# A change to a kernel

A Trainium2 kernel in raw Bass. Each change is traced through the code before it is run; then its result is given, and at the end why.

## The inputs

From the reference program:

~~~python
kernel_name = 'mk_perceiver_d4_seqx_r4_02ad7a'
~~~

The reference program's inputs, by name, type and shape:

~~~text
x: float32 [16, 64, 256]
ctx_1024: float32 [16, 256, 256]
mask_BxS2_bf1: bool [16, 256]
mask_BxS2_bk0: bool [16, 256]
L0_xattn_wq_w: float32 [256, 256]
L0_xattn_wq_b: float32 [256]
L0_xattn_wk_w: float32 [256, 256]
L0_xattn_wk_b: float32 [256]
L0_xattn_wv_w: float32 [256, 256]
L0_xattn_wv_b: float32 [256]
L0_xattn_wo_w: float32 [256, 256]
L0_xattn_wo_b: float32 [256]
L0_attn_W_q: float32 [256, 256]
L0_attn_W_k: float32 [256, 256]
L0_attn_W_v: float32 [256, 256]
L0_attn_W_o: float32 [256, 256]
L0_attn_beta_param: float32 [16]
L0_ffn_Wq: float32 [256, 256]
L0_ffn_bq: float32 [256]
L0_ffn_Wk: float32 [256, 256]
L0_ffn_bk: float32 [256]
L0_ffn_Wv: float32 [256, 256]
L0_ffn_bv: float32 [256]
L0_ffn_Wp: float32 [256, 256]
L0_ffn_bp: float32 [256]
L0_ffn_Wr: float32 [15, 256]
L0_ffn_br: float32 [15]
L0_ffn_Ws: float32 [2, 256]
L0_ffn_bs: float32 [2]
L0_ffn_temperature: float32 [16, 1, 1]
L0_ffn_query_embedding: float32 [16, 1, 16]
L1_xattn_ln_gamma: float32 [256]
L1_xattn_ln_beta: float32 [256]
L1_xattn_w_q: float32 [256, 1024]
L1_xattn_w_kv: float32 [256, 2048]
L1_xattn_w_out: float32 [1024, 256]
L1_xattn_b_out: float32 [256]
L1_xattn_gate: float32 [1]
L1_attn_in_proj_w: float32 [512, 256]
L1_attn_conv_w: float32 [256, 2]
L1_attn_conv_b: float32 [256]
L1_attn_x_proj_w: float32 [96, 256]
L1_attn_dt_proj_w: float32 [256, 64]
L1_attn_dt_proj_b: float32 [256]
L1_attn_A_log: float32 [256, 16]
L1_attn_Dp: float32 [256]
L1_attn_out_proj_w: float32 [256, 256]
L1_attn_mnorm_g: float32 [256]
L1_attn_mnorm_b: float32 [256]
L1_attn_n1_g: float32 [256]
L1_attn_n1_b: float32 [256]
L1_attn_n2_g: float32 [256]
L1_attn_n2_b: float32 [256]
L1_attn_n3_g: float32 [256]
L1_attn_n3_b: float32 [256]
L1_attn_ffn_w1: float32 [1024, 256]
L1_attn_ffn_w2: float32 [256, 1024]
L1_attn_fe_w: float32 [256, 256]
L1_attn_fe_b: float32 [256]
L1_ffn_W1: float32 [1024, 256]
L1_ffn_b1: float32 [1024]
L1_ffn_W2: float32 [256, 1024]
L1_ffn_b2: float32 [256]
L2_xattn_Wq: float32 [256, 256]
L2_xattn_bq: float32 [256]
L2_xattn_Wk: float32 [256, 256]
L2_xattn_bk: float32 [256]
L2_xattn_Wv: float32 [256, 256]
L2_xattn_bv: float32 [256]
L2_xattn_Wo: float32 [256, 256]
L2_xattn_bo: float32 [256]
L2_attn_Wq: float32 [256, 256]
L2_attn_Wk: float32 [256, 256]
L2_attn_Wv: float32 [256, 256]
L2_attn_Wb: float32 [256, 4]
L2_attn_conv_q_w: float32 [256, 4]
L2_attn_conv_k_w: float32 [256, 4]
L2_attn_conv_v_w: float32 [256, 4]
L2_attn_ms_w3: float32 [256, 3]
L2_attn_ms_w15: float32 [256, 15]
L2_attn_ms_w31: float32 [256, 31]
L2_attn_kernel_mix_w: float32 [192, 64]
L2_attn_channel_mixer_w: float32 [256, 256]
L2_attn_fusion_w1: float32 [268, 512]
L2_attn_fusion_b1: float32 [512]
L2_attn_fusion_w2: float32 [512, 12]
L2_attn_fusion_b2: float32 [12]
L2_attn_o_norm_w: float32 [64]
L2_attn_Wo: float32 [256, 256]
L2_ffn_prototypes: float32 [32, 256]
L2_ffn_B: float32 [32, 16, 256]
L2_ffn_A: float32 [32, 256, 16]
L2_ffn_bias: float32 [32, 256]
L2_ffn_temp: float32 []
L3_xattn_rms_scale: float32 [256]
L3_xattn_q_w: float32 [4, 256, 64]
L3_xattn_kv_w: float32 [2, 1, 256, 64]
L3_xattn_out_w: float32 [4, 64, 256]
L3_attn_W_in: float32 [256, 512]
L3_attn_conv_w: float32 [512, 1, 4]
L3_attn_conv_b: float32 [512]
L3_attn_W_x: float32 [512, 48]
L3_attn_W_dt: float32 [16, 512]
L3_attn_b_dt: float32 [512]
L3_attn_A_log: float32 [512, 16]
L3_attn_D: float32 [512]
L3_attn_W_out: float32 [512, 256]
L3_ffn_w_up: float32 [1024, 256]
L3_ffn_w_down: float32 [256, 1024]
~~~

## The kernel

This version passes the check below. Parts that the changes do not touch are left out, as marked.

~~~python
from contextlib import ExitStack
from itertools import zip_longest
import numpy as np
import concourse.bass as bass
from concourse import mybir
F32 = mybir.dt.float32
BF16 = mybir.dt.bfloat16
U8 = mybir.dt.uint8
ALU = mybir.AluOpType
ACT = mybir.ActivationFunctionType
AX_X = mybir.AxisListType.X
P = 128
BATCH, SEQ, D = 16, 64, 256
TOKENS = BATCH * SEQ
TILES = TOKENS // P
PER_TILE = P // SEQ
CTX = 256
CTX_TILE = PER_TILE * CTX
CHUNKS = D // P
BANK = 512
LN_EPS = 1e-5
NEG = float(np.finfo(np.float32).min)
WMAX = (7552, 8464)
LAYERS = [0, 1, 2, 3, 4, 5, 6, 7, 8, 9, 10, 11]
class Core:
# ... lines 26 to 31 stand in the diff
        self.xnT = self.sb(ctx, "xn_feat", [P, CHUNKS, TOKENS])
        self.ctxT = self.sb(ctx, "ctx_feat", [P, CHUNKS, BATCH * CTX])
        self.ident = self.sb(ctx, "ident", [P, P])
        self.hmask16 = self.sb(ctx, "hmask16", [P, 8])
        self.fold = self.sb(ctx, "fold", [P, SEQ])
# ... lines 37 to 40 left out
        self.weights = [self.sb(ctx, f"weights{i}", [P, WMAX[i]]) for i in range(2)]
        self.banks = ctx.enter_context(nc.psum_tensor("banks", [P, 8, BANK], F32))
    def sb(self, ctx, name, shape, dt=F32):
# ... lines 44 to 50 stand in the diff
        names = sorted(self.used)
        self.used = set()
        with self.nc.Block() as block:
            @block.sync
            def _(sp):
                for name in names:
                    sp.sem_clear(self.sems[name])
def linker(eng, sem, start=0):
    count = [start]
    def link(ins):
        count[0] += 1
        ins.then_inc(sem, 1)
        eng.wait_ge(sem, count[0])
    return link
def normalize(k, src=None, turn=True, scale=None, shift=None):
    src = k.x if src is None else src
    nc = k.nc
    with nc.Block() as block:
        @block.vector
        def _(dve):
            link = linker(dve, k.sem("dve_step"))
# ... lines 72 to 80 left out
            for h in range(2):
# ... lines 82 to 84 left out
                for t in range(4 * h, 4 * h + 4):
                    nc.vector.tensor_scalar(k.xn[:, t, :], src[:, t, :], k.meanvar[:, t, 0:1], k.rstd[:, t:t + 1],
                                            ALU.subtract, ALU.mult).then_inc(k.sem("xn_ready"), 1)
        @block.scalar
        def _(act):
# ... lines 90 to 93 left out
            for h in range(TILES // 4 if turn else 0):
                for c in range(CHUNKS):
                    act.wait_ge(k.sem("xnT_in_psum"), CHUNKS * h + c + 1)
                    out, raw = k.xnT[:, c, h * BANK:(h + 1) * BANK], k.banks[:, CHUNKS * h + c, :]
# ... lines 98 to 112 left out
def project(k, jobs, src=None, chunks=CHUNKS, tokens=TOKENS, then=None):
    nc = k.nc
    src = k.xnT if src is None else src
# ... lines 116 to 138 left out
            def _(dve):
                for n, (j, h) in enumerate(halves):
                    dve.wait_ge(k.sem("product_used"), n + 1)
                    then(jobs[j][2][:, h * BANK:(h + 1) * BANK])
# ... lines 143 to 152 left out
                nc.scalar.activation(e, e, ACT.Exp, scale=-1.0).then_inc(k.sem("exp_ready"), 1)
# ... lines 154 to 157 left out
        def _(pool):
            for n, (x, e, low) in enumerate(parts):
                pool.wait_ge(k.sem("rounded_ready"), n + 1)
                nc.gpsimd.tensor_tensor(low, e, low, ALU.subtract).then_inc(k.sem("low_ready"), 1)
# ... lines 162 to 164 left out
                dve.wait_ge(k.sem("exp_ready"), n + 1)
# ... lines 166 to 174 left out
    def __init__(self, k, ctx, keys, qchunks, kchunks, vfeat, head, pairs, scale, unroll, jobs, copied=False, topk=False, gated=False,
                 split=False):
        self.keys, self.qchunks, self.kchunks, self.head, self.scale = keys, qchunks, kchunks, head, scale
        self.vfeat, self.copied, self.topk, self.unroll, self.split = vfeat, copied, topk, unroll, split
# ... lines 179 to 187 left out
        self.rows = 2 * head
# ... lines 189 to 192 left out
        self.at = [[] for _ in range(n + self.fold_lag + 3)]
# ... lines 194 to 216 left out
        self.q_heads = k.sb(ctx, "q_heads", [P, bufs, qchunks, self.seqs, P // head * SEQ])
        self.kT = k.sb(ctx, "kT", [P, bufs, kchunks, self.seqs * keys]) if kchunks else None
        self.v = k.sb(ctx, "v", [P, bufs, self.seqs * self.kparts, vfeat])
        self.moving = k.sb(ctx, "unit_rows", [P, bufs, CHUNKS, self.seqs * keys])
        self.probs = k.sb(ctx, "probs", [P, 2, 4, keys])
        self.probsT = k.sb(ctx, "probsT", [P, 2, self.kparts, BANK])
        self.own = k.sb(ctx, "own_out", [P, 2, 4 * self.rows])
        self.factor = k.sb(ctx, "own_factor", [P, n, 4, 2])
        self.oT = k.sb(ctx, "oT", [P, min(2, unroll), qchunks, P])
        self.rowmax = k.sb(ctx, "rowmax", [P, n, 4])
        self.rowsum = k.sb(ctx, "rowsum", [P, n, 4])
        self.sum = k.sb(ctx, "branch", [P, D])
        self.keys_of = None
        self.oT_scale = self.oT_bias = None
    def score(self, k, g):
        flat = k.banks[:, 2 * (g % 2):2 * (g % 2) + 2, :].rearrange("p b n -> p (b n)")
        return flat[:, 0:4 * self.keys].rearrange("p (i n) -> p i n", i=4)
# ... lines 234 to 244 left out
    def bank(self, k, kind, j, i, h):
        return k.banks[:, self.bank_of(self.order.index((kind, j, i, h))), :]
    def wait_job(self, k, eng, kind, j, i, h):
        eng.wait_ge(k.sem("job_ready"), self.order.index((kind, j, i, h)) + 1)
# ... lines 249 to 254 left out
        before = [m for m in range(n) if self.bank_of(m) == self.bank_of(n)]
# ... lines 256 to 261 left out
                eng.wait_ge(k.sem("probsT_ready"), turned)
    def wait_turned_banks(self, k, eng, s):
        for bank in (4, 5):
# ... lines 265 to 287 left out
            pe.wait_ge(k.sem("own_ready"), g + 1)
# ... lines 289 to 299 left out
                pe.wait_ge(k.sem("probsT_ready"), g)
# ... lines 301 to 305 left out
            last.then_inc(k.sem("probs_turned"), 1)
# ... lines 307 to 313 left out
            pe.wait_ge(k.sem("q_heads_ready"), (u * a.seqs + ub) * a.qchunks + max(pair[0] for pair in pairs) + 1)
# ... lines 315 to 317 left out
                pe.wait_ge(k.sem("scores_copied" if a.copied else "exp_ready"), s - 1)
# ... lines 319 to 323 left out
            last.then_inc(k.sem("scores_ready"), 1)
# ... lines 325 to 329 left out
                pe.wait_ge(k.sem("values_ready"), (u + 1) * a.nv)
            pe.wait_ge(k.sem("probsT_ready"), g + 1)
# ... lines 332 to 339 left out
            last.then_inc(k.sem("out_ready"), 1)
# ... lines 341 to 353 left out
                act.wait_ge(k.sem("branch_read"), j - 1)
# ... lines 355 to 364 left out
            act.wait_ge(k.sem("probs_turned"), g + 1)
            if g >= 2:
                act.wait_ge(k.sem("out_ready"), g - 1)
            w = len(a.groups[g][4]) * P
            nc.scalar.copy(a.probsT[0:a.krows, g % 2, :, 0:w], a.turned(k)[0:a.krows, :, 0:w]).then_inc(k.sem("probsT_ready"), 1)
        run(a.slot(s, 2))
        if a.topk and s < n:
            act.wait_ge(k.sem("scores_ready"), s + 1)
            if s >= 2:
                act.wait_ge(k.sem("outside_ready"), s - 1)
            nc.scalar.copy(a.masked[:, s % 2, :, :], a.score(k, s)).then_inc(k.sem("scores_copied"), 1)
        g = s - a.exp_lag
        if 0 <= g < n:
            act.wait_ge(k.sem("rowmax_ready"), g + 1)
            if g >= 2:
                act.wait_ge(k.sem("probs_turned"), g - 1)
# ... lines 381 to 384 left out
            last.then_inc(k.sem("exp_ready"), 1)
        run(a.slot(s, 3))
def attend_dve(k, a, dve, link, job, mask=None):
# ... lines 388 to 402 left out
                dve.wait_ge(k.sem("scores_ready"), g + 1)
                if mask is not None:
                    if g >= 2:
                        dve.wait_ge(k.sem("probs_turned"), g - 1)
# ... lines 407 to 410 left out
                                        ALU.mult).then_inc(k.sem("rowmax_ready"), 1)
# ... lines 412 to 422 left out
            dve.wait_ge(k.sem("out_ready"), g + 1)
# ... lines 424 to 428 left out
                                    ALU.mult).then_inc(k.sem("own_ready"), 1)
# ... lines 430 to 438 left out
                                    m[:, :].unsqueeze(2).broadcast_to([P, n, SEQ]), ALU.mult).then_inc(k.sem("q_heads_ready"), 1)
# ... lines 440 to 446 left out
    rows = seqs * CTX // P
# ... lines 448 to 453 left out
        bank = a.bank(k, kind, j, i, h)
# ... lines 455 to 481 left out
                last = nc.tensor.matmul(bank[:, 0:17], a.oT[:, j % 2, c, :], w["wgate"][:, c, :], start=(c == 0), stop=(c == CHUNKS - 1))
# ... lines 483 to 485 left out
                last = nc.tensor.matmul(bank[:, 0:D], a.oT[:, j % 2, c, :], w["wo"][:, c, :], start=(c == 0), stop=(c == a.qchunks - 1))
# ... lines 487 to 493 left out
        rows, out = P, a.v[:, j % 2, i:i + BANK // width, h * BANK:h * BANK + width]
    else:
        width, rows = D, SEQ
        out = a.v[0:SEQ, j % 2, :, :]
    copy(out, a.bank(k, "v", j, i, h)[0:rows, :].rearrange("p (i w) -> p i w", w=width)).then_inc(k.sem("values_ready"), 1)
def act_jobs(k, a, bk, gate=None, values=False):
# ... lines 500 to 504 left out
                act.wait_ge(k.sem("q_heads_ready"), j * PER_TILE * a.qchunks)
# ... lines 506 to 517 left out
def dve_jobs(k, a, link, t, bo=None, factor=None, gate=None, factor_of=None, values=True):
# ... lines 519 to 531 left out
                nc.vector.tensor_tensor(a.sum[:, :], src, bo, ALU.add).then_inc(k.sem("branch_read"), 1)
                dve.wait_ge(k.sem("branch_read"), j + 1)
# ... lines 534 to 539 left out
                last.then_inc(k.sem("branch_read"), 1)
    return job
def pairs16():
    return [[(fc, fc, fc, 32 * j) for j in range(4)] for fc in range(CHUNKS)]
# ... lines 544 to 549 left out
        def _(sp):
            sp.dma_start(mask8[:, :], k.dram[name]).then_inc(k.sem("mask_loaded"), 16)
            sp.wait_ge(k.sem("mask_loaded"), 16)
    k.clear()
def context_attention(k, w, topk):
    nc = k.nc
    unroll = TILES
    with ExitStack() as ctx:
        a = Attention(k, ctx, CTX, CHUNKS, CHUNKS, D, 16, pairs16(), 0.25, unroll, context_jobs(CHUNKS, D), copied=topk, topk=topk)
        a.oT_bias = w["bv"]
        qT = k.xn[:, :, :].rearrange("p t d -> p (t d)").rearrange("p (c n) -> p c n", c=CHUNKS)
# ... lines 561 to 569 left out
        with nc.Fori(0, TILES // unroll) as t:
# ... lines 571 to 591 left out
                        nc.vector.tensor_scalar(a.rowmax[:, g, :], best[:, :, 0], -a.scale, None, ALU.mult).then_inc(k.sem("rowmax_ready"), 1)
# ... lines 593 to 597 left out
                dve.wait_ge(k.sem("exp_ready"), g + 1)
# ... lines 599 to 603 left out
            with nc.Block() as block:
                @block.gpsimd
                def _(pool):
# ... lines 607 to 616 left out
                    for s in range(len(a.groups) + 1):
# ... lines 618 to 627 left out
                            pool.wait_ge(k.sem("scores_copied"), s + 1)
# ... lines 629 to 635 left out
                        if s >= 1:
                            g = s - 1
                            pool.wait_ge(k.sem("topk_step"), 64 * (g + 1))
                            pool.wait_ge(k.sem("exp_ready"), g + 1)
                            nc.gpsimd.tensor_tensor(work[:, g % 2], a.masked[:, g % 2], work[:, g % 2],
                                                    ALU.subtract).then_inc(k.sem("outside_ready"), 1)
                @block.tensor
                def _(pe):
                    attend_pe(k, a, pe, projections(k, a, w, t, lambda j, c: k.ctxT[:, c, ctx_cols(j)]))
                @block.scalar
                def _(act):
                    attend_act(k, a, act, act_jobs(k, a, w["bk"], values=topk))
                @block.vector
                def _(dve):
                    link = linker(dve, k.sem("dve_step"))
                    best_keys.done = 0
                    attend_dve(k, a, dve, link, dve_jobs(k, a, link, t, w["bo"], values=not topk), best_keys if topk else None)
# ... lines 653 to 658 left out
def self_attention(k, w, a, qT, kT, mask=None, gates=None, factor_of=None, factor=None, bo=None):
    nc = k.nc
    unroll = a.unroll
    with nc.Fori(0, TILES // unroll) as t:
# ... lines 663 to 665 left out
        with nc.Block() as block:
            @block.gpsimd
            def _(pool):
                for j in range(unroll):
                    mask_queries(k, a, pool, j, lambda c, b: qT[:, c, bass.ds((t * unroll + j) * P + b * SEQ, SEQ)])
                    copy_rows(k, a, pool, j, k.xnT[:, :, bass.ds((t * unroll + j) * P, P)])
            @block.tensor
            def _(pe):
                attend_pe(k, a, pe, projections(k, a, w, t, None))
            @block.scalar
            def _(act):
                attend_act(k, a, act, act_jobs(k, a, None, gate=gates and gates[0]))
            @block.vector
            def _(dve):
                link = linker(dve, k.sem("dve_step"))
                jobs = dve_jobs(k, a, link, t, bo=bo, factor=factor,
                                gate=gates and (lambda dve, j: gates[1](dve, link, j)),
# ... lines 683 to 724 stand in the diff
        with nc.Block() as block:
            @block.scalar
            def _(act):
                for c in range(CHUNKS):
                    nc.scalar.activation(sq[:, c, :], qT[:, c, :], ACT.Square).then_inc(k.sem("squares_ready"), 1)
                for n, (c, h) in enumerate(parts):
                    act.wait_ge(k.sem("norm_in_psum"), n + 1)
# ... lines 732 to 778 stand in the diff
    unroll = TILES
    normalize(k, src=k.xn, scale=w["gamma"], shift=w["beta"])
    with ExitStack() as ctx:
        a = Attention(k, ctx, CTX, inner // P, inner // P, inner, 64, pairs64(inner // P, False), 0.125, unroll,
# ... lines 783 to 785 left out
        with nc.Block() as block:
            @block.scalar
            def _(act):
                nc.scalar.activation(opening[:, :], w["gate"], ACT.Tanh)
        with nc.Fori(0, TILES // unroll) as t:
            def ctx_cols(u):
                return bass.ds((t * a.units + u) * CTX, CTX)
            with nc.Block() as block:
                @block.gpsimd
                def _(pool):
                    for u in range(a.units):
                        if u:
                            copy_rows(k, a, pool, u, k.ctxT[:, :, ctx_cols(u)])
                        pool.wait_ge(k.sem("queries_ready"), 2 * (u // PER_TILE + 1))
# ... lines 800 to 803 left out
                def _(pe):
                    attend_pe(k, a, pe, projections(k, a, w, t, lambda u, c: k.ctxT[:, c, ctx_cols(u)],
                                                    lambda j, c: k.xnT[:, c, bass.ds((t * unroll + j) * P, P)]))
                @block.scalar
                def _(act):
                    attend_act(k, a, act, act_jobs(k, a, None))
                @block.vector
                def _(dve):
                    link = linker(dve, k.sem("dve_step"))
                    attend_dve(k, a, dve, link, dve_jobs(k, a, link, t, w["bo"], factor=opening[:, 0:1]))
            k.clear()
BUILDERS |= {1: layer1_attn, 2: layer2_ffn, 3: layer3_xattn}
def layout_attention(g, out):
    a = "L0_attn_"
    later = (np.arange(SEQ)[None, :] > (np.arange(P) % SEQ)[:, None]) * np.float32(NEG)
    out[1] = dict(wq=_mat(g[a + "W_q"].T), wk=_mat(g[a + "W_k"].T), wv=_mat(g[a + "W_v"].T), wo=_mat(g[a + "W_o"].T),
                  beta=_col(np.repeat(g[a + "beta_param"], 16)), causal=later.astype(np.float32))
# ... lines 821 to 827 stand in the diff
    a = "L1_xattn_"
    kv = g[a + "w_kv"]
    out[3] = dict(wq=_mat(g[a + "w_q"]), wk=_mat(kv[:, :1024]), wv=_mat(kv[:, 1024:]), wo=_mat(g[a + "w_out"]),
                  gamma=_col(g[a + "ln_gamma"]), beta=_col(g[a + "ln_beta"]), bo=_row(g[a + "b_out"]), gate=_row(g[a + "gate"]))
def rms_inverse(k, ones, src, squares, inv, chunks, scale_rows):
    nc = k.nc
    with nc.Block() as block:
        @block.gpsimd
        def _(pool):
            for n in range(chunks):
                if n >= 2:
                    pool.wait_ge(k.sem("sumsq_ready"), n - 1)
                cols = src[:, :, n * BANK:(n + 1) * BANK]
                nc.gpsimd.tensor_tensor(squares[:, n % 2, :, :], cols, cols, ALU.mult).then_inc(k.sem("squares_ready"), 1)
        @block.scalar
        def _(act):
            for n in range(chunks):
                act.wait_ge(k.sem("sumsq_ready"), n + 1)
                nc.scalar.activation(inv[:, n * BANK:(n + 1) * BANK], k.banks[:, n % 4, :], ACT.Sqrt, bias=scale_rows["eps"],
                                     scale=1.0 / D).then_inc(k.sem("rms_ready"), 1)
        @block.tensor
        def _(pe):
            for n in range(chunks):
                pe.wait_ge(k.sem("squares_ready"), n + 1)
# ... lines 852 to 857 left out
        def _(dve):
            for n in range(chunks):
                cols = slice(n * BANK, (n + 1) * BANK)
                dve.wait_ge(k.sem("rms_ready"), n + 1)
                nc.vector.reciprocal(inv[:, cols], inv[:, cols]).then_inc(k.sem("inverse_ready"), 1)
# ... lines 863 to 867 left out
def rotate(k, straight, swapped, cos, sin, batch, n):
    nc = k.nc
    with nc.Block() as block:
        @block.gpsimd
        def _(pool):
            for c in range(straight.shape[1]):
                v = swapped[:, c, :].rearrange("p (b q) -> p b q", q=n)
                nc.gpsimd.tensor_tensor(v, v, sin.unsqueeze(1).broadcast_to([P, batch, n]), ALU.mult).then_inc(k.sem("sine_ready"), 1)
# ... lines 876 to 885 left out
def layer9_xattn(k, w):
# ... lines 887 to 889 left out
    with ExitStack() as ctx:
        a = Attention(k, ctx, CTX, CHUNKS, 0, P, 64, pairs64(CHUNKS, True), 0.125, unroll, context_jobs(0, P), copied=True)
        qT = k.xn[:, :, :].rearrange("p t d -> p (t d)").rearrange("p (c n) -> p c n", c=CHUNKS)
        kT = k.sb(ctx, "kT_all", [P, 1, keys_all])
# ... lines 894 to 899 left out
            def _(sp):
                sp.dma_start(mask8[:, :], k.dram["mask_last"]).then_inc(k.sem("mask_loaded"), 16)
                sp.wait_ge(k.sem("mask_loaded"), 16)
            @block.vector
            def _(dve):
                nc.vector.memset(eps[:, :], 1e-6)
                nc.vector.tensor_scalar(gain[:, :], w["rms"], 1.0, None, ALU.add)
# ... lines 907 to 929 left out
                                            ALU.add).then_inc(k.sem("scores_copied"), 1)
                    dve.wait_ge(k.sem("scores_copied"), g + 1)
# ... lines 932 to 941 left out
                            pool.wait_ge(k.sem("scores_copied"), a.per_tile * (j - 1))
# ... lines 943 to 947 left out
                def _(pe):
                    attend_pe(k, a, pe, projections(k, a, w, t, None))
                @block.scalar
                def _(act):
                    attend_act(k, a, act, act_jobs(k, a, None))
                @block.vector
                def _(dve):
                    link = linker(dve, k.sem("dve_step"))
                    attend_dve(k, a, dve, link, dve_jobs(k, a, link, t), mask(link))
# ... lines 957 to 965 left out
    xq, xqT, hq, hqT, ident, x_turned, h_turned = buf
# ... lines 967 to 1006 left out
                link = linker(act, k.sem("act_step"))
# ... lines 1008 to 1022 left out
                link = linker(dve, k.sem("dve_step"))
# ... lines 1024 to 1064 left out
            def _(act):
                nc.scalar.copy(ident[:, :], k.ident[:, :])
            @block.tensor
            def _(pe):
                pe.wait_ge(k.sem("abs_ready"), 1)
                nc.tensor.matmul(k.banks[:, 1, 0:2], w["ones"], tot[:, :], start=True, stop=True).then_inc(k.sem("total_ready"), 1)
# ... lines 1071 to 1106 left out
        def finish(dve, link, t, j):
            nc.vector.scalar_tensor_tensor(work[:, 0:D], k.banks[:, 4, 0:D], sc[:, j % 2, 6:7], w["b2"], ALU.mult, ALU.add).then_inc(k.sem("added"), 1)
            dve.wait_ge(k.sem("added"), j + 1)
            link(nc.vector.tensor_tensor(k.x[:, t, :], k.x[:, t, :], work[:, 0:D], ALU.add))
# ... lines 1111 to 1131 left out
            def _(pe):
                pe.wait_ge(k.sem("abs_ready"), 1)
                nc.tensor.matmul(k.banks[:, 1, 0:2], w["ones"], tot[:, :], start=True, stop=True).then_inc(k.sem("total_ready"), 1)
# ... lines 1135 to 1167 left out
        def finish(dve, link, t, j):
            nc.vector.tensor_tensor(k.x[:, t, :], k.x[:, t, :], k.banks[:, 4, 0:D], ALU.add).then_inc(k.sem("added"), 1)
        two_layers(k, F32, TILES, x_act, x_dve, h_act, lambda *_: None, h_dve, finish, w1, w2,
                   (xq, xqT, hq, hqT, k.ident[:, :], k.banks[:, 5, :], k.banks[:, 0:2, :].rearrange("p b n -> p (b n)")))
PROTOS, RANK = 32, 16
# ... lines 1173 to 1348 left out
STATES = 16
# ... lines 1350 to 1362 left out
        def _(dve):
            link = linker(dve, k.sem("dve_step"))
            for t in range(TILES):
                dve.wait_ge(k.sem("tile_ready"), t + 1)
                evacuate(dve, link, t, k.banks[:, t % 2, 0:D])
# ... lines 1368 to 1390 left out
        def _(act):
            for c, (_, out, _, _, tmp) in enumerate(items):
                act.wait_ge(k.sem("taps_done"), n * (ntaps - 1) + c + 1)
                nc.scalar.activation(out, tmp, ACT.Silu)
# ... lines 1395 to 1414 left out
        def _(act):
            nc.scalar.activation(neg_a[:, :, :], a_log, ACT.Exp).then_inc(k.sem("a_ready"), 1)
        @block.gpsimd
        def _(pool):
            nc.gpsimd.memset(decay[:, :, :], 0.0)
# ... lines 1420 to 1525 left out
        def finish(dve, link, t, psum):
            nc.vector.tensor_tensor(k.x[:, t, :], k.x[:, t, :], psum, ALU.add).then_inc(k.sem("tile_used"), 1)
# ... lines 1528 to 1534 left out
            def _(pool):
                nc.gpsimd.tensor_copy(s[:, :, :], k.xn[:, :, :])
# ... lines 1537 to 1557 left out
                def _(dve):
                    nc.vector.tensor_tensor(u[:, :, :], u[:, :, :], z[:, :, :], ALU.mult)
# ... lines 1560 to 1566 left out
            def _(dve):
                link = linker(dve, k.sem("dve_step"))
                for op, row in ((ALU.mult, w["mg"]), (ALU.add, w["mb"])):
                    link(nc.vector.tensor_tensor(k.xn[:, :, :], k.xn[:, :, :], row.unsqueeze(1).broadcast_to([P, TILES, D]), op))
                nc.vector.tensor_tensor(s[:, :, :], s[:, :, :], k.xn[:, :, :], ALU.add)
# ... lines 1572 to 1601 left out
DH = 4
HD = D // DH
# ... lines 1604 to 1611 left out
        def _(pool):
            nc.gpsimd.memset(eps, 1e-6).then_inc(k.sem("eps_ready"), 1)
            for n, (x, s) in enumerate(parts):
                pool.wait_ge(k.sem("inverse_ready"), n + 1)
                nc.gpsimd.tensor_tensor(x, x, s, ALU.mult)
# ... lines 1617 to 1625 left out
        def _(pe):
            for n, (x, s) in enumerate(parts):
                pe.wait_ge(k.sem("squares_ready"), n + 1)
                nc.tensor.matmul(k.banks[:, n, :], same64, s, start=True, stop=True).then_inc(k.sem("sums_in_psum"), 1)
        @block.vector
        def _(dve):
            for n, (x, s) in enumerate(parts):
                dve.wait_ge(k.sem("norm_ready"), n + 1)
                nc.vector.reciprocal(s, s).then_inc(k.sem("inverse_ready"), 1)
# ... lines 1635 to 1655 left out
                def _(pool):
                    nc.gpsimd.tensor_tensor(kb[:, :, :], kk[:, :, :], vb[:, :, :], ALU.mult).then_inc(k.sem("kb_ready"), 1)
                    pool.wait_ge(k.sem("kb_ready"), 1)
                    nc.gpsimd.tensor_tensor(vb[:, :, :], v[:, :, :], vb[:, :, :], ALU.mult)
# ... lines 1660 to 1707 left out
                def _(act):
                    for n in range(4):
                        act.wait_ge(k.sem("mix_ready"), n + 1)
                        nc.scalar.copy(mixed[:, n // 2, (n % 2) * BANK:(n % 2 + 1) * BANK], k.banks[:, n, :])
# ... lines 1712 to 1723 left out
def delta_tiles(k, ctx, w, sources):
# ... lines 1725 to 1748 left out
    def heads(bank, width):
        return B[:, bank, 0:DH * width].rearrange("p (h n) -> p h n", h=DH)
# ... lines 1751 to 1759 left out
    with nc.Fori(0, TILES // unroll) as t:
        def cols(j):
            return bass.ds((t * unroll + j) * P, P)
        with nc.Block() as block:
# ... lines 1764 to 1956 left out
            def _(dve):
# ... lines 1958 to 1991 left out
                def mix(j):
# ... lines 1993 to 2028 left out
                    dst = k.x[:, t * unroll + j, :]
# ... lines 2030 to 2034 left out
def layout_delta(g, out):
# ... lines 2036 to 2048 left out
    for h in range(DH):
        for r0 in range(0, 192, 64):
            row = 192 * h + r0
# ... lines 2052 to 2061 left out
def build(nc, dram, places, layers):
    with ExitStack() as ctx:
        k = Core(nc, ctx, dram)
        loaded = ctx.enter_context(nc.semaphore("weights_loaded"))
        first = ctx.enter_context(nc.semaphore("first_loads"))
        rest = ctx.enter_context(nc.semaphore("rest_loads"))
        stored = ctx.enter_context(nc.semaphore("out_stored"))
        with nc.Block() as block:
            @block.sync
            def _(sp):
                sp.dma_start(k.x[:, :, :], dram["x"].rearrange("(t c) s d -> (c s) t d", c=PER_TILE)).then_inc(first, 16)
                sp.dma_start(k.ident[:, :], dram["ident"]).then_inc(first, 16)
                for name, table in (("hmask16", k.hmask16), ("hmask64", k.hmask64), ("fold", k.fold)):
                    sp.dma_start(table[:, :], dram[name]).then_inc(rest, 16)
                n = dram[f"w{layers[0]}"].shape[1]
                sp.dma_start(k.weights[layers[0] % 2][:, 0:n], dram[f"w{layers[0]}"]).then_inc(loaded, 16)
                sp.dma_start(k.ctxT[:, :, :], dram["ctxT"].rearrange("(c p) n -> p c n", p=P)).then_inc(rest, 16)
# ... lines 2079 to 2084 stand in the diff
                def _(sp):
                    sp.wait_ge(loaded, 16 * (i + 1))
                    if i == 0:
# ... lines 2088 to 2092 left out
            for name, (at, shape) in places[layer].items():
                size = int(np.prod(shape[1:]))
                v = k.weights[layer % 2][0:shape[0], at:at + size]
                if len(shape) == 3:
# ... lines 2097 to 2102 stand in the diff
                sp.dma_start(dram["out"].rearrange("(t c) s d -> (c s) t d", c=PER_TILE), k.x[:, :, :]).then_inc(stored, 16)
                sp.wait_ge(stored, 16)
def _mat(w):
    w = np.asarray(w)
    return np.ascontiguousarray(w.reshape(-1, P, w.shape[1]).transpose(1, 0, 2)) if w.shape[0] >= P else w[:, None, :]
def _col(v):
    return np.ascontiguousarray(np.asarray(v).reshape(-1, P).T)
def _row(v):
    v = np.asarray(v).reshape(1, -1)
    return np.broadcast_to(v, (P, v.shape[1]))
def layout(inp):
# ... lines 2114 to 2116 left out
    out[0] = dict(wq=_mat(g[a + "wq_w"].T), wk=_mat(g[a + "wk_w"].T), wv=_mat(g[a + "wv_w"].T), wo=_mat(g[a + "wo_w"].T),
                  bq=_col(g[a + "wq_b"]), bk=_col(g[a + "wk_b"]), bv=_col(g[a + "wv_b"]), bo=_row(g[a + "wo_b"]))
    a = "L2_xattn_"
    out[6] = dict(wq=_mat(g[a + "Wq"]), wk=_mat(g[a + "Wk"]), wv=_mat(g[a + "Wv"]), wo=_mat(g[a + "Wo"]),
                  bq=_col(g[a + "bq"]), bk=_col(g[a + "bk"]), bv=_col(g[a + "bv"]), bo=_row(g[a + "bo"]))
# ... lines 2122 to 2128 left out
def kernel(**inputs):
# ... lines 2130 to 2142 left out
    for layer, pieces in layout(inputs).items():
        if layer not in LAYERS:
            continue
        at, place, flat = 0, {}, []
        for name, piece in pieces.items():
            rows = piece.shape[0]
# ... lines 2149 to 2164 left out
~~~

## The check

Each version is built for the chip and then run in the instruction-level simulator with its race detector on. The run must end, and the outputs must be finite and agree with the reference within bounds. A version can fail by a data race, a semaphore race, a deadlock, NaN or inf, wrong values, a read of memory that it has not written, or a refusal by the build. The simulator fills memory that was never written with NaN and refuses most reads of bytes that still belong to an earlier tile.

## Change 1, to the kernel above

~~~diff
--- before.py
+++ after.py
@@ -26,6 +26,7 @@
     def __init__(self, nc, ctx, dram):
         self.nc, self.ctx, self.dram = nc, ctx, dram
         self.sems, self.used = {}, set()
+        self.layer = None
         self.prefix = ""
         self.x = self.sb(ctx, "x_tok", [P, TILES, D])
         self.xn = self.sb(ctx, "xn_tok", [P, TILES, D])
@@ -44,7 +45,7 @@
         return ctx.enter_context(self.nc.sbuf_tensor(f"{self.prefix}{name}", shape, dt))
     def sem(self, name):
         if name not in self.sems:
-            self.sems[name] = self.ctx.enter_context(self.nc.semaphore(name))
+            self.sems[name] = self.layer.enter_context(self.nc.semaphore(name))
         self.used.add(name)
         return self.sems[name]
     def clear(self):
@@ -683,42 +684,225 @@
                                 factor_of=factor_of and (lambda dve, j: factor_of(dve, link, j)))
                 attend_dve(k, a, dve, link, jobs, mask and mask(link))
         k.clear()
+class Short:
+    def __init__(self, k, ctx, w, qT, kT, causal):
+        self.w, self.qT, self.kT = w, qT, kT
+        self.scores_used = "causal_added" if causal else "shifted"
+        self.own = k.sb(ctx, "own_heads", [P, 4])
+        self.q_heads = k.sb(ctx, "q_heads", [P, 2, CHUNKS, PER_TILE, 4 * SEQ])
+        self.v = k.sb(ctx, "v_pad", [P, 2, 2, D])
+        self.ones = k.sb(ctx, "ones_pad", [P, 2, 32])
+        self.raw = k.sb(ctx, "raw_scores", [P, 2, 16, SEQ])
+        self.probs = k.sb(ctx, "probs", [P, 2, 16, SEQ])
+        self.probsT = k.sb(ctx, "probsT", [P, 2, 8, P])
+        self.rowmax = k.sb(ctx, "rowmax", [P, TILES, 16])
+        self.rinv = k.sb(ctx, "row_inverse", [P, PER_TILE, P])
+        self.oT = k.sb(ctx, "oT", [P, TILES, CHUNKS, P])
+def short_pool(k, a, pool, causal):
+    nc = k.nc
+    nc.gpsimd.tensor_tensor(a.own[:, :], k.hmask16[:, 0:4], k.hmask16[:, 4:8], ALU.add).then_inc(k.sem("own_ready"), 1)
+    nc.gpsimd.memset(a.ones[:, :, :], 0.0).then_inc(k.sem("pads_ready"), 1)
+    nc.gpsimd.memset(a.v[:, :, :, :], 0.0).then_inc(k.sem("pads_ready"), 1)
+    pool.wait_ge(k.sem("pads_ready"), 2)
+    for ab in range(2):
+        nc.gpsimd.memset(a.ones[:, ab, 16 * ab:16 * ab + 16], 1.0).then_inc(k.sem("pads_ready"), 1)
+    pool.wait_ge(k.sem("own_ready"), 1)
+    def heads(j):
+        if j >= 2:
+            pool.wait_ge(k.sem("scores_ready"), j - 1)
+        for fc in range(CHUNKS):
+            for sb in range(PER_TILE):
+                last = nc.gpsimd.tensor_tensor(a.q_heads[:, j % 2, fc, sb, :].rearrange("p (h q) -> p h q", q=SEQ),
+                                               a.qT[:, fc, j * P + sb * SEQ:j * P + (sb + 1) * SEQ].unsqueeze(1).broadcast_to([P, 4, SEQ]),
+                                               a.own[:, :].unsqueeze(2).broadcast_to([P, 4, SEQ]), ALU.mult)
+        last.then_inc(k.sem("q_heads_ready"), 1)
+    heads(0)
+    for j in range(TILES):
+        if j + 1 < TILES:
+            heads(j + 1)
+        if causal:
+            pool.wait_ge(k.sem("rowmax_ready"), j + 1)
+            if j >= 2:
+                pool.wait_ge(k.sem("exp_ready"), j - 1)
+            raw = a.raw[:, j % 2, :, :]
+            nc.gpsimd.tensor_tensor(a.probs[:, j % 2, :, :], raw, a.rowmax[:, j, :].unsqueeze(2).broadcast_to([P, 16, SEQ]),
+                                    ALU.subtract).then_inc(k.sem("shifted"), 1)
+def short_pe(k, a, pe, branch=None):
+    nc, w = k.nc, a.w
+    def values(j):
+        if j >= 1:
+            pe.wait_ge(k.sem("values_ready"), j)
+        for c in range(CHUNKS):
+            last = nc.tensor.matmul(k.banks[:, 2, 0:D], k.xnT[:, c, j * P:(j + 1) * P], w["wv"][:, c, :], start=(c == 0), stop=(c == CHUNKS - 1))
+        last.then_inc(k.sem("values_in_psum"), 1)
+    for s in range(TILES + 4):
+        j = s
+        if j < TILES:
+            pe.wait_ge(k.sem("q_heads_ready"), j + 1)
+            if j >= 1:
+                pe.wait_ge(k.sem(a.scores_used), j)
+            for fc in range(CHUNKS):
+                for sb in range(PER_TILE):
+                    for m in range(2):
+                        for r in range(2):
+                            rows = slice(64 * r, 64 * r + 64)
+                            at = ((fc * 2 + m) * PER_TILE + sb) * SEQ
+                            last = nc.tensor.matmul(k.banks[:, r, at:at + SEQ], a.q_heads[rows, j % 2, fc, sb, m * P:(m + 1) * P],
+                                                    a.kT[rows, fc, j * P + sb * SEQ:j * P + (sb + 1) * SEQ], start=True, stop=True)
+            last.then_inc(k.sem("scores_ready"), 1)
+            values(j)
+        if branch:
+            branch(s)
+        j = s - 1
+        if 0 <= j < TILES:
+            pe.wait_ge(k.sem("exp_ready"), j + 1)
+            if j >= 1:
+                pe.wait_ge(k.sem("probsT_ready"), j)
+            for i in range(8):
+                last = nc.tensor.transpose(k.banks[:, 4 + i // 4, (i % 4) * P:(i % 4 + 1) * P],
+                                           a.probs[:, j % 2, 2 * i:2 * i + 2, :].rearrange("p b n -> p (b n)"), k.ident[:, :])
+            last.then_inc(k.sem("probs_turned"), 1)
+        j = s - 2
+        if 0 <= j < TILES:
+            pe.wait_ge(k.sem("probsT_ready"), j + 1)
+            pe.wait_ge(k.sem("values_ready"), j + 1)
+            if j >= 1:
+                pe.wait_ge(k.sem("normed"), j)
+            for sums in range(2):
+                for fc in range(CHUNKS):
+                    for ab in range(2):
+                        for turn in range(2):
+                            for q in range(4):
+                                sb, r, m = (q + turn) % 2, q // 2, q % 2
+                                rows = slice(64 * sb, 64 * sb + 64)
+                                f = fc * P + 32 * q
+                                own = a.ones[rows, ab, :] if sums else a.v[rows, j % 2, ab, f:f + 32]
+                                at = (sums * CHUNKS + fc) * SEQ
+                                last = nc.tensor.matmul(k.banks[32 * q:32 * q + 32, 6 + sb, at:at + SEQ], own,
+                                                        a.probsT[rows, j % 2, r * 4 + fc * 2 + m, ab * SEQ:(ab + 1) * SEQ],
+                                                        start=(ab == 0), stop=(ab == 1))
+            last.then_inc(k.sem("out_ready"), 1)
+def short_act(k, a, act, values=None):
+    nc = k.nc
+    for s in range(TILES + 1):
+        j = s
+        if j < TILES:
+            act.wait_ge(k.sem("shifted"), j + 1)
+            if j >= 2:
+                act.wait_ge(k.sem("probs_turned"), j - 1)
+            nc.scalar.activation(a.probs[:, j % 2, :, :], a.probs[:, j % 2, :, :], ACT.Exp, scale=0.25).then_inc(k.sem("exp_ready"), 1)
+            if values:
+                values(j)
+        j = s - 1
+        if 0 <= j < TILES:
+            act.wait_ge(k.sem("probs_turned"), j + 1)
+            if j >= 2:
+                act.wait_ge(k.sem("out_ready"), j - 1)
+            nc.scalar.copy(a.probsT[:, j % 2, :, :], k.banks[:, 4:6, :].rearrange("p b (i n) -> p (b i) n", n=P)).then_inc(k.sem("probsT_ready"), 1)
+def padded_values(k, a, j):
+    src = k.banks[:, 2, 0:D].rearrange("p (h e d) -> p h e d", e=2, d=16)
+    dst = a.v[:, j % 2, :, :].rearrange("p s (h e d) -> p s h e d", e=2, d=16)
+    return src, dst
+def short_dve(k, a, dve, link, causal, values=None, finish=None):
+    nc = k.nc
+    for s in range(TILES + 4):
+        j = s
+        if j < TILES:
+            dve.wait_ge(k.sem("scores_ready"), j + 1)
+            score = k.banks[:, 0:2, :].rearrange("p r (i n) -> p (r i) n", n=SEQ)
+            if causal is not None:
+                if j >= 2:
+                    dve.wait_ge(k.sem("shifted"), j - 1)
+                raw = a.raw[:, j % 2, :, :]
+                nc.vector.tensor_tensor(raw, score, causal.unsqueeze(1).broadcast_to([P, 16, SEQ]), ALU.add).then_inc(k.sem(a.scores_used), 1)
+                dve.wait_ge(k.sem(a.scores_used), j + 1)
+                nc.vector.reduce_max(a.rowmax[:, j, :], raw, AX_X).then_inc(k.sem("rowmax_ready"), 1)
+            else:
+                link(nc.vector.reduce_max(a.rowmax[:, j, :], score, AX_X))
+                if j >= 2:
+                    dve.wait_ge(k.sem("probs_turned"), j - 1)
+                nc.vector.tensor_tensor(a.probs[:, j % 2, :, :], score, a.rowmax[:, j, :].unsqueeze(2).broadcast_to([P, 16, SEQ]),
+                                        ALU.subtract).then_inc(k.sem("shifted"), 1)
+            if values:
+                values(j)
+        if finish:
+            finish(s)
+        j = s - 2
+        if 0 <= j < TILES:
+            dve.wait_ge(k.sem("out_ready"), j + 1)
+            link(nc.vector.reciprocal(a.rinv[:, :, :], k.banks[:, 6:8, P:2 * P]))
+            nc.vector.tensor_tensor(a.oT[:, j, :, :].rearrange("p c (b q) -> p b c q", q=SEQ),
+                                    k.banks[:, 6:8, 0:P].rearrange("p b (c q) -> p b c q", q=SEQ),
+                                    a.rinv[:, :, :].rearrange("p b (c q) -> p b c q", q=SEQ), ALU.mult).then_inc(k.sem("normed"), 1)
 def layer1_attn(k, w):
     nc = k.nc
     with ExitStack() as ctx:
-        a = Attention(k, ctx, SEQ, CHUNKS, 0, D, 16, pairs16(), 0.25, 4, [("v", 0, 0)], copied=True)
         qT = k.sb(ctx, "qT", [P, CHUNKS, TOKENS])
         kT = k.sb(ctx, "kT_all", [P, CHUNKS, TOKENS])
-        a.oT_scale = share = k.sb(ctx, "dot_share", [P, CHUNKS])
+        share = k.sb(ctx, "dot_share", [P, CHUNKS])
+        a = Short(k, ctx, w, qT, kT, True)
         project(k, [(w[n], c * P, o[:, c, :], None, ACT.Identity) for n, o in (("wq", qT), ("wk", kT)) for c in range(CHUNKS)])
         with nc.Block() as block:
+            @block.gpsimd
+            def _(pool):
+                short_pool(k, a, pool, True)
+            @block.tensor
+            def _(pe):
+                def branch(s):
+                    j = s - 3
+                    if 0 <= j < TILES:
+                        pe.wait_ge(k.sem("normed"), j + 1)
+                        if j:
+                            pe.wait_ge(k.sem("branch_read"), j)
+                        else:
+                            pe.wait_ge(k.sem("wo_shared"), 1)
+                        for c in range(CHUNKS):
+                            last = nc.tensor.matmul(k.banks[:, 3, 0:D], a.oT[:, j, c, :], w["wo"][:, c, :], start=(c == 0), stop=(c == CHUNKS - 1))
+                        last.then_inc(k.sem("branch_in_psum"), 1)
+                short_pe(k, a, pe, branch)
             @block.scalar
             def _(act):
-                nc.scalar.activation(share[:, :], w["beta"], ACT.Sigmoid, scale=-1.0)
+                link = linker(act, k.sem("act_step"))
+                def values(j):
+                    act.wait_ge(k.sem("values_in_psum"), j + 1)
+                    if j >= 2:
+                        act.wait_ge(k.sem("out_ready"), j - 1)
+                    else:
+                        act.wait_ge(k.sem("pads_ready"), 4)
+                    src, dst = padded_values(k, a, j)
+                    for ab in range(2):
+                        last = nc.scalar.copy(dst[:, ab, :, ab, :], src[:, :, ab, :])
+                    last.then_inc(k.sem("values_ready"), 1)
+                link(nc.scalar.activation(share[:, :], w["beta"], ACT.Sigmoid, scale=-1.0))
+                for c in range(CHUNKS):
+                    last = nc.scalar.activation(w["wo"][:, c, :], w["wo"][:, c, :], ACT.Copy, scale=share[:, c:c + 1])
+                last.then_inc(k.sem("wo_shared"), 1)
+                short_act(k, a, act, values)
+            @block.vector
+            def _(dve):
+                link = linker(dve, k.sem("dve_step"))
+                def finish(s):
+                    j = s - 3
+                    if 0 <= j < TILES:
+                        dve.wait_ge(k.sem("branch_in_psum"), j + 1)
+                        nc.vector.tensor_tensor(k.x[:, j, :], k.banks[:, 3, 0:D], k.x[:, j, :], ALU.add).then_inc(k.sem("branch_read"), 1)
+                short_dve(k, a, dve, link, w["causal"], finish=finish)
         k.clear()
-        def mask(link):
-            def causal(dve, g, j, b, n):
-                pr = a.probs[:, g % 2, 0:n, :]
-                nc.vector.tensor_tensor(pr, a.score(k, g)[:, 0:n, :], w["causal"].unsqueeze(1).broadcast_to([P, n, SEQ]),
-                                        ALU.add).then_inc(k.sem("scores_copied"), 1)
-                dve.wait_ge(k.sem("scores_copied"), g + 1)
-                link(nc.vector.reduce_max(a.rowmax[:, g, 0:n], pr, AX_X))
-            return causal
-        self_attention(k, w, a, qT, kT, mask)
 def layer2_ffn(k, w):
     nc = k.nc
     with ExitStack() as ctx:
-        a = Attention(k, ctx, SEQ, CHUNKS, 0, D, 16, pairs16(), 0.25, 4, [("v", 0, 0)], gated=True)
         qT = k.sb(ctx, "qT", [P, CHUNKS, TOKENS])
         kT = k.sb(ctx, "kT_all", [P, CHUNKS, TOKENS])
         sq = k.sb(ctx, "q_squares", [P, CHUNKS, TOKENS])
-        a.oT_bias = w["bv"]
+        a = Short(k, ctx, w, qT, kT, False)
         heat = k.sb(ctx, "heat", [P, 2, CHUNKS])
         softplus(k, [(w["temp"], heat[:, 0, :], heat[:, 1, :])])
-        gate = k.sb(ctx, "gates", [P, 17])
-        best = k.sb(ctx, "gates_best", [P, 8])
-        cols = k.sb(ctx, "gate_cols", [P, 10])
-        factor = k.sb(ctx, "gate_factor", [P, 1])
+        gate = k.sb(ctx, "gates", [P, TILES, 17])
+        best = k.sb(ctx, "gates_best", [P, TILES, 8])
+        top = k.sb(ctx, "gates_top", [P, TILES, 2])
+        total = k.sb(ctx, "gates_total", [P, TILES, 2])
+        mixed = k.sb(ctx, "gates_mixed", [P, TILES, 4])
+        factor = k.sb(ctx, "gate_factor", [P, TILES])
         project(k, [(w[n], c * P, o[:, c, :], w[bn][:, c:c + 1], ACT.Identity)
                     for n, bn, o in (("wq", "bq", qT), ("wk", "bk", kT)) for c in range(CHUNKS)])
         parts = [(c, h) for c in range(CHUNKS) for h in range(TOKENS // BANK)]
@@ -732,47 +916,95 @@
                     nc.scalar.activation(sq[:, c, h * BANK:(h + 1) * BANK], k.banks[:, n, :], ACT.Sqrt).then_inc(k.sem("norm_ready"), 1)
             @block.tensor
             def _(pe):
-                pe.wait_ge(k.sem("squares_ready"), CHUNKS)
                 for n, (c, h) in enumerate(parts):
+                    pe.wait_ge(k.sem("squares_ready"), c + 1)
                     nc.tensor.matmul(k.banks[:, n, :], w["same16"], sq[:, c, h * BANK:(h + 1) * BANK],
                                      start=True, stop=True).then_inc(k.sem("norm_in_psum"), 1)
             @block.vector
             def _(dve):
                 link = linker(dve, k.sem("dve_step"))
-                dve.wait_ge(k.sem("norm_ready"), len(parts))
-                link(nc.vector.reciprocal(sq[:, :, :], sq[:, :, :]))
-                link(nc.vector.tensor_tensor(qT[:, :, :], qT[:, :, :], sq[:, :, :], ALU.mult))
-                for c in range(CHUNKS):
-                    nc.vector.tensor_scalar(qT[:, c, :], qT[:, c, :], w["qe"][:, c:c + 1], w["temp"][:, c:c + 1], ALU.add, ALU.mult)
+                for n, (c, h) in enumerate(parts):
+                    at = slice(h * BANK, (h + 1) * BANK)
+                    dve.wait_ge(k.sem("norm_ready"), n + 1)
+                    link(nc.vector.reciprocal(sq[:, c, at], sq[:, c, at]))
+                    link(nc.vector.tensor_tensor(qT[:, c, at], qT[:, c, at], sq[:, c, at], ALU.mult))
+                    nc.vector.tensor_scalar(qT[:, c, at], qT[:, c, at], w["qe"][:, c:c + 1], w["temp"][:, c:c + 1], ALU.add, ALU.mult)
         k.clear()
-        def gate_act(act, j):
-            act.wait_ge(k.sem("gate_max_ready"), j + 1)
-            nc.scalar.activation(gate[:, 0:15], gate[:, 0:15], ACT.Exp, bias=cols[:, 0:1], accum_out=cols[:, 2:3])
-            nc.scalar.activation(gate[:, 15:17], gate[:, 15:17], ACT.Exp, bias=cols[:, 1:2],
-                                 accum_out=cols[:, 3:4]).then_inc(k.sem("gate_exp_ready"), 1)
-        def gate_dve(dve, link, j):
-            a.wait_job(k, dve, "g", j, 0, 0)
-            nc.vector.tensor_tensor(gate[:, :], a.bank(k, "g", j, 0, 0)[:, 0:17], w["bgate"], ALU.add).then_inc(k.sem("gates_read"), 1)
-            dve.wait_ge(k.sem("gates_read"), j + 1)
-            nc.vector.reduce_max(cols[:, 0:1], gate[:, 0:15], AX_X)
-            link(nc.vector.reduce_max(cols[:, 1:2], gate[:, 15:17], AX_X))
-            nc.vector.tensor_scalar(cols[:, 0:2], cols[:, 0:2], -1.0, None, ALU.mult).then_inc(k.sem("gate_max_ready"), 1)
-        def gate_factor(dve, link, j):
-            dve.wait_ge(k.sem("gate_exp_ready"), j + 1)
-            link(nc.vector.reciprocal(cols[:, 2:4], cols[:, 2:4]))
-            link(nc.vector.max(best[:, :], gate[:, 0:15]))
-            link(nc.vector.reduce_sum(cols[:, 4:5], best[:, 0:3], AX_X))
-            link(nc.vector.tensor_tensor(cols[:, 4:5], cols[:, 4:5], cols[:, 2:3], ALU.mult))
-            link(nc.vector.tensor_scalar(cols[:, 5:7], gate[:, 15:17], cols[:, 3:4], None, ALU.mult))
-            link(nc.vector.reduce_sum(cols[:, 7:8], cols[:, 5:7], AX_X))
-            link(nc.vector.scalar_tensor_tensor(cols[:, 7:8], cols[:, 7:8], 2.0, cols[:, 5:6], ALU.mult, ALU.mult))
-            link(nc.vector.scalar_tensor_tensor(cols[:, 8:9], cols[:, 4:5], 6.0, cols[:, 6:7], ALU.mult, ALU.mult))
-            link(nc.vector.tensor_tensor(factor[:, :], cols[:, 7:8], cols[:, 8:9], ALU.add))
-        self_attention(k, w, a, qT, kT, gates=(gate_act, gate_dve), factor_of=gate_factor, factor=factor[:, 0:1])
+        def branch_bank(j):
+            return k.banks[:, (0, 1, 2, 4)[j // 2], j % 2 * D:(j % 2 + 1) * D]
         with nc.Block() as block:
+            @block.gpsimd
+            def _(pool):
+                short_pool(k, a, pool, False)
+                nc.gpsimd.tensor_tensor(k.x[:, :, :], k.x[:, :, :], w["bo"].unsqueeze(1).broadcast_to([P, TILES, D]),
+                                        ALU.add).then_inc(k.sem("bias_added"), 1)
+            @block.tensor
+            def _(pe):
+                def gates(s):
+                    j = s - 3
+                    if 0 <= j < TILES:
+                        pe.wait_ge(k.sem("normed"), j + 1)
+                        for c in range(CHUNKS):
+                            last = nc.tensor.matmul(k.banks[:, 3, 17 * j:17 * (j + 1)], a.oT[:, j, c, :], w["wgate"][:, c, :],
+                                                    start=(c == 0), stop=(c == CHUNKS - 1))
+                        last.then_inc(k.sem("gate_in_psum"), 1)
+                short_pe(k, a, pe, gates)
+                pe.wait_ge(k.sem(a.scores_used), TILES)
+                for j in range(TILES):
+                    for c in range(CHUNKS):
+                        last = nc.tensor.matmul(branch_bank(j), a.oT[:, j, c, :], w["wo"][:, c, :], start=(c == 0), stop=(c == CHUNKS - 1))
+                    last.then_inc(k.sem("branch_in_psum"), 1)
+            @block.scalar
+            def _(act):
+                short_act(k, a, act)
+                act.wait_ge(k.sem("gates_shifted"), 2)
+                nc.scalar.activation(gate[:, :, :], gate[:, :, :], ACT.Exp).then_inc(k.sem("gate_exp_ready"), 1)
             @block.vector
             def _(dve):
-                nc.vector.tensor_tensor(k.x[:, :, :], k.x[:, :, :], w["bo"].unsqueeze(1).broadcast_to([P, TILES, D]), ALU.add)
+                link = linker(dve, k.sem("dve_step"))
+                def values(j):
+                    dve.wait_ge(k.sem("values_in_psum"), j + 1)
+                    if j >= 2:
+                        dve.wait_ge(k.sem("out_ready"), j - 1)
+                    else:
+                        dve.wait_ge(k.sem("pads_ready"), 4)
+                    src, dst = padded_values(k, a, j)
+                    row = w["bv"].rearrange("p (h e d) -> p h e d", e=2, d=16)
+                    for ab in range(2):
+                        last = nc.vector.tensor_tensor(dst[:, ab, :, ab, :], src[:, :, ab, :], row[:, :, ab, :], ALU.add)
+                    last.then_inc(k.sem("values_ready"), 1)
+                def wide(col, n):
+                    return col.unsqueeze(2).broadcast_to([P, TILES, n])
+                short_dve(k, a, dve, link, None, values)
+                dve.wait_ge(k.sem("gate_in_psum"), TILES)
+                logits = k.banks[:, 3, 0:17 * TILES].rearrange("p (t n) -> p t n", n=17)
+                link(nc.vector.tensor_tensor(gate[:, :, :], logits, w["bgate"].unsqueeze(1).broadcast_to([P, TILES, 17]), ALU.add))
+                spans = (slice(0, 15), slice(15, 17))
+                for i, at in enumerate(spans):
+                    last = nc.vector.reduce_max(top[:, :, i], gate[:, :, at], AX_X)
+                link(last)
+                for i, at in enumerate(spans):
+                    nc.vector.tensor_tensor(gate[:, :, at], gate[:, :, at], wide(top[:, :, i], at.stop - at.start),
+                                            ALU.subtract).then_inc(k.sem("gates_shifted"), 1)
+                dve.wait_ge(k.sem("gate_exp_ready"), 1)
+                for j in range(TILES):
+                    nc.vector.max(best[:, j, :], gate[:, j, 0:15])
+                for i, at in enumerate(spans):
+                    last = nc.vector.reduce_sum(total[:, :, i], gate[:, :, at], AX_X)
+                link(last)
+                nc.vector.reciprocal(total[:, :, :], total[:, :, :])
+                link(nc.vector.reduce_sum(mixed[:, :, 0], best[:, :, 0:3], AX_X))
+                link(nc.vector.tensor_tensor(mixed[:, :, 0], mixed[:, :, 0], total[:, :, 0], ALU.mult))
+                link(nc.vector.tensor_tensor(mixed[:, :, 1:3], gate[:, :, 15:17], wide(total[:, :, 1], 2), ALU.mult))
+                link(nc.vector.reduce_sum(mixed[:, :, 3], mixed[:, :, 1:3], AX_X))
+                link(nc.vector.scalar_tensor_tensor(mixed[:, :, 3], mixed[:, :, 3], 2.0, mixed[:, :, 1], ALU.mult, ALU.mult))
+                link(nc.vector.scalar_tensor_tensor(mixed[:, :, 0], mixed[:, :, 0], 6.0, mixed[:, :, 2], ALU.mult, ALU.mult))
+                link(nc.vector.tensor_tensor(factor[:, :], mixed[:, :, 3], mixed[:, :, 0], ALU.add))
+                dve.wait_ge(k.sem("bias_added"), 1)
+                for j in range(TILES):
+                    dve.wait_ge(k.sem("branch_in_psum"), j + 1)
+                    nc.vector.scalar_tensor_tensor(k.x[:, j, :], branch_bank(j), factor[:, j:j + 1], k.x[:, j, :], ALU.mult, ALU.add)
+        k.clear()
 def layer3_xattn(k, w):
     nc = k.nc
     inner = 1024
@@ -821,7 +1053,7 @@
     a = "L0_ffn_"
     same = (np.arange(P)[:, None] // 16 == np.arange(P)[None, :] // 16).astype(np.float32)
     out[2] = dict(wq=_mat(g[a + "Wq"].T), wk=_mat(g[a + "Wk"].T), wv=_mat(g[a + "Wv"].T), wo=_mat(g[a + "Wp"].T),
-                  bq=_col(g[a + "bq"]), bk=_col(g[a + "bk"]), bv=_col(g[a + "bv"]), bo=_row(g[a + "bp"]),
+                  bq=_col(g[a + "bq"]), bk=_col(g[a + "bk"]), bv=_row(g[a + "bv"]), bo=_row(g[a + "bp"]),
                   temp=_col(np.repeat(g[a + "temperature"].reshape(-1), 16)), qe=_col(g[a + "query_embedding"].reshape(-1)),
                   wgate=_mat(np.concatenate([g[a + "Wr"], g[a + "Ws"]]).T),
                   bgate=_row(np.concatenate([g[a + "br"], g[a + "bs"]])), same16=same)
@@ -2079,6 +2311,7 @@
                 sp.wait_ge(first, 2 * 16)
         for i, layer in enumerate(layers):
             k.prefix = f"sub{layer}_"
+            k.sems, k.layer = {}, ExitStack()
             normalize(k)
             with nc.Block() as block:
                 @block.sync
@@ -2097,6 +2330,9 @@
                     v = v.rearrange("p (a b) -> p a b", a=shape[1])
                 w[name] = v
             BUILDERS[layer](k, w)
+            if k.used:
+                k.clear()
+            k.layer.close()
         with nc.Block() as block:
             @block.sync
             def _(sp):
~~~

### Trace

1. Hunks in order.
- `Core`: adds `self.layer`. `sem()` enters semaphores on `self.layer`. `build` sets `k.sems, k.layer = {}, ExitStack()` per layer, then clears and closes.
- New `Short` buffers and `short_pool/pe/act/dve`: banks 0,1 scores, 2 values, 3 branch or gates, 4,5 transposed probabilities, 6,7 outputs and sums.
- `layer1_attn`: uses `Short` with a causal mask, and scales `w["wo"]` in place.
- `layer2_ffn`: per-part normalisation, batched gates, and a branch in `branch_bank(j)` over banks 0,1,2,4.
- Layout: `bv` changes from `_col` to `_row`.

2. Semaphore lifetime. Could a name be used before `self.layer` exists? The opening load block uses `first`, `rest` and `loaded`, which come from `ctx`; `normalize(k)` follows the assignment. Could a recycled semaphore keep a count? `clear()` clears everything in `used`, and `if k.used: k.clear()` precedes `k.layer.close()`. Names used before an earlier clear were cleared there. Re-creating a semaphore under an old name rests on the builder, which is not printed.

3. Space. Core: 3 × 8192 + 32768 + 64064 + about 800 = 122208 bytes, plus small left-out tables. `Short`: 16 + 8192 + 4096 + 256 + 3 × 8192 + 512 + 1024 + 8192 = 46864. `qT`, `kT`, `sq`: 24576. The gates take about 1.1 KiB. The sum is near 195000 against about 212992, so it fits. Layer 2's weights are near 2750 columns of 7552, even with the wider `bv`.

4. Score indices. `own` adds `hmask16[:, 0:4]` and `[:, 4:8]`, so row group r holds heads 4r+h. The block at `((fc*2+m)*2+sb)*64` in bank r covers head fc·8+4r+2m+b, with b·64+q as the partition. Eight blocks of 64 fill 512 columns. Do different row tiles share a bank? `k.banks[:, r, at:at + SEQ]` uses rows 64r, so each row tile has its own bank. Closed.

5. Output indices. Transpose i = r·4+fc·2+m puts sb·64+key on partitions. In `out`, q = 2r+m gives heads 2q and 2q+1, matching `f = fc * P + 32 * q`. `ab=0` starts and `ab=1` accumulates. Can another start clear the open group? A start clears the bank × quadrant; quadrant q of bank 6+sb is visited once per `ab` for each (sums, fc), so the groups never overlap. Row tile sb goes only to bank 6+sb. The padded half of `v` and `ones` is zero from the Pool memsets, and the copy waits `pads_ready` 4 for j<2.

6. Layer 1 buffers. Pool writes `probs[j%2]` after `exp_ready` j-1, not `probs_turned`. Can it overwrite tile j-2 while PE turns it? Pool also waits `rowmax_ready` j+1, which follows `scores_ready` j+1. PE turns tile j-2 at step j-1, before the scores of step j, and the Trainium skill's tensor-engine page says matmuls start and end in program order. For j=2, turn 0 (step 1) precedes scores 2. Closed. `raw` is protected by `shifted` j-1, `probsT` by `out_ready` j-1, `q_heads` by `scores_ready` j-1, and bank 2 by `values_ready` j.

7. Layer 1 progress. PE step 0 needs `q_heads_ready` 1. PE step 5 needs `causal_added` 5 (DVE step 4) and `values_ready` 5. Act's `values(4)` needs `out_ready` 3, tile 2, which is PE step 4. `out` tile 3 at step 5 needs `normed` 3, DVE step 4. The branch for tile 2 needs `normed` 3 and `branch_read` 2, also DVE step 4. Last: branch 7 runs at step 10 < 12. No cycle. `wo` is rescaled before `wo_shared`, on which branch 0 waits; `share` is linked before use.

8. Layer 2 loop. DVE's `values(j)` waits `out_ready` j-1, tile j-2, which is PE step j. For j=4, PE step 4 needs `values_ready` 4, `normed` 2 and exp of tile 3, all from DVE step 3 or earlier. No cycle. `probs[j%2]` waits `probs_turned` j-1. Score banks are read twice, the first read linked and the second giving `shifted`.

9. Normalisation parts. PE waits `squares_ready` c+1, act writes the root after `norm_in_psum` n+1, and DVE waits `norm_ready` n+1. The squares of chunk c finish before its `qT` is rewritten. Closed.

10. Gate arithmetic. Each span subtracts its own maximum; `gates_shifted` 2 precedes Exp; the top-three sum, reciprocals and factors 2 and 6 reproduce the removed lines. The bias in the values equals a bias after normalisation. The `best` writes and the totals precede `link(last)`. `bo` is added by Pool before `bias_added`, on which DVE waits before touching `k.x`.

11. Final branch, write side. PE waits `shifted` 8, which frees banks 0 and 1; bank 2 is free because `out` 7 waited `values_ready` 8, and bank 4 because it waited `probsT_ready` 8. PE then runs all eight tiles with no further wait: tile 0 is bank 0 columns 0:256, tile 1 bank 0 columns 256:512, and so on to tile 6 at bank 4 0:256 and tile 7 at bank 4 256:512.

12. Final branch, read side. DVE does `dve.wait_ge(k.sem("branch_in_psum"), j + 1)` and reads `branch_bank(j)`. For j=0 the count 1 is enough, while PE may be writing tile 1 in the same bank. Does anything order PE's tile j+1 against the read of even tile j? `gate_in_psum` 8 comes before any branch matmul; `gate_exp_ready` and `bias_added` come from act and Pool and say nothing of PE's branch matmuls. So nothing does. The bytes are disjoint, yet the Trainium skill's PSUM page says a TensorE write and a VectorE read in one bank × quadrant collide even at disjoint columns, and wants guarding by bank.

13. Could timing hide it? DVE spends some two dozen small instructions on the gates while PE does 16 fp32 matmuls of 256 columns. If DVE starts late, banks 0 and 1 are already quiet. If it catches up, tile 6 is read as soon as its count arrives, exactly while tile 7 is written to bank 4. If PE finishes everything first, no cycle coincides. The code guarantees neither; whether the detector judges by order or by actual overlap is not settled by the printed lines.

14. Weighing. Indices, accumulation groups, space and progress close. The one open place is a shared bank with a PE write and a DVE read that no semaphore orders, in layer 2's last loop. The forecast is a data race by PSUM bank conflict, with a pass possible if the detector goes only by overlapping bytes or by simulated times that miss.

Verdict before the run: it fails with a data race (chance of passing: 45 in 100).

### Result

The version failed with a data race.

~~~text
PsumBankConflict: PSUM bank conflict (core 0): DVE READ(banks) and the earlier PE WRITE(banks) both use PSUM bank 0, partitions 0-31, and nothing orders them: the earlier instruction is PE instruction #2352 and engine DVE is only synchronized with PE instructions through #2350.
Prior Instruction I-9523 :  PE Matmult out=[dt.float32@banks_set+256:[[4096, 128], [1, 256]]] in=[dt.float32@weights0_set+1792:[[7552, 128], [1, 256]], dt.float32@sub2_oT_set+384:[[2048, 128], [1, 128]]] start_tensor_calc=False stop_tensor_calc=True tile_size=(128, 128) tile_position=(0, 0)  update:S[branch_in_psum]++1
Current Instruction I-9725 : DVE TensorScalarPtr wait:S[branch_in_psum]>=1 out=[dt.float32@x_tok_set:[[2048, 128], [1, 256]]] in=[dt.float32@banks_set:[[4096, 128], [1, 256]], dt.float32@sub2_gate_factor_set:[[8, 128], [1, 1]], dt.float32@x_tok_set:[[2048, 128], [1, 256]]] op0=AluOpType.mult reverse0=False op1=AluOpType.add reverse1=False apply_transpose=False is_tensor_scalar_addr=False is_scalar_tensor_tensor=True is_tensor_tensor_scan=False negate_second_output=False 
~~~

## Trying a fix

Step 12 found this fault: I-9725 is DVE's read of `branch_bank(0)` after `branch_in_psum` 1, and I-9523 is PE's write of tile 1 at `banks_set+256`, both in bank 0. Each even tile's read needs the odd tile's count too.

~~~diff
--- before.py
+++ after.py
@@ -1003,5 +1003,5 @@
                 dve.wait_ge(k.sem("bias_added"), 1)
                 for j in range(TILES):
-                    dve.wait_ge(k.sem("branch_in_psum"), j + 1)
+                    dve.wait_ge(k.sem("branch_in_psum"), 2 * (j // 2) + 2)
                     nc.vector.scalar_tensor_tensor(k.x[:, j, :], branch_bank(j), factor[:, j:j + 1], k.x[:, j, :], ALU.mult, ALU.add)
         k.clear()
~~~

The waits become 2, 2, 4, 4, 6, 6, 8, 8, so both matmul groups of a bank finish before DVE reads it. PE reaches 8 without waiting on DVE in that loop, so no deadlock arises, and no buffer or increment is added. The earlier readers of banks 0, 1, 2 and 4 are ordered already. The remaining risk is a later fault that this message hid, such as a wrong value or a semaphore refusal. Chance of passing: 87 in 100.

The patched version passed the check.

The run confirms that the added order removes the conflict and that nothing else fails; the patched version was not run on a chip. The patch cures the fault. Only the even tiles' waits grow by one; the odd tiles' counts are what they were. It gives up reading an even tile while PE writes the odd tile of its bank, which is the very overlap that had to go. The two-tile packing and the batched gates stay.

## Why change 1 failed

The deciding rule is that a TensorE write and a VectorE read of one bank × quadrant must be ordered even at disjoint columns. The check applies it, and the Trainium skill's PSUM page states it.

Before the change, each branch product was a job of its own: `bank_of` chose its bank, and the matmul wrote `bank[:, 0:D]`. A wait on that job's place in `job_ready` therefore covered what was written to the bank so far; what kept later jobs off it likely stands in lines that are left out.

A run on the chip could go wrong: the PSUM page measures an error, and mostly wrong read data, when two such accesses overlap in time. Whether they overlap in this kernel was not run.

The trace in hindsight. Steps 11 and 12 decided it. Step 13 left open whether the checker judges by order or by overlap; "nothing orders them" settles it as order. Step 8's "all from DVE step 3 or earlier" is inexact: exp of tile 3 is issued by act, at its step 3, after DVE's `shifted` 4, which comes from DVE step 3; the absence of a cycle still holds. Step 2's reuse of semaphore names rested on an unprinted builder, and step 3's sum left out tables not printed; the patched version keeps both unchanged and passes.

To carry over. When matmul results for several tiles are packed into one PSUM bank and another engine drains them, check that each drain is ordered against every matmul into the quadrants of that bank that it reads, not merely against those of its own tile. Either the drain waits for the matmul, or the matmul waits for the drain.
